# FitzHugh-Nagumo RK4 integration with tanh coupling, then attention and gated feed-forward

A Trainium2 kernel in raw Bass, and a series of changes to it. Each change is traced through the code, then its result is given.

The kernel runs T = 128 Runge-Kutta steps of four stages each. In every stage the scalar engine computes tanh of q, the tensor engine multiplies it by the coupling matrix with both split into fp16 high and low parts, and the vector engine forms the next q in add_coupling. The scalar, vector and tensor engines unroll eight steps per loop iteration, while the gpsimd engine feeds drive_now and saves trace one step at a time. Before the loop a max over the coupling matrix passes through two small tensor-engine operations to give the scale; after it come layer norm, causal attention, conditional attention and a gated feed-forward block, all through the eight PSUM banks. Counting semaphores order the engines, in the loop with waits on thresholds computed from the loop value.

## The inputs

The reference program's inputs, by name, type and shape:

~~~text
x: float32 [8, 128, 256]
cond_2048: float32 [8, 256]
L0_cond_coupling: float32 [256, 256]
L0_cond_bias: float32 [256]
L0_attn_qkv: float32 [256, 768]
L0_attn_o_proj: float32 [256, 256]
L0_attn_gamma: float32 [256]
L0_attn_beta: float32 [256]
L0_cond2_Wq: float32 [16, 128, 8]
L0_cond2_Wk: float32 [16, 128, 8]
L0_cond2_Wv: float32 [16, 128, 8]
L0_cond2_Wo: float32 [128, 128]
L0_ffn_w_gate_up: float32 [2048, 256]
L0_ffn_w_down: float32 [256, 1024]
~~~

## The kernel

This version passes the check below.

~~~python
from contextlib import ExitStack
import concourse.bass as bass
from concourse import mybir
P = 128
B, T, N = 8, 128, 256
NC = N // P
COLS = NC * B
TOK = B * T
HALF = 512
INTER = 1024
NJ = INTER // P
HEADS, DK = 16, 8
DT = 0.01
EPS_P = 0.08
ALPHA, BETA, CLAMP = 0.7, 0.8, 20.0
P_SHIFT = ALPHA / BETA
E2 = 0.5 * DT * EPS_P
LN_EPS = 1e-5
NEG = -1e30
UNROLL = 8
MASKED = -3e38
STEP = [0.5 * DT, 0.5 * DT, DT, DT / 6.0]
LINEAR = [0.5 * DT, 0.5 * DT, DT, 1.0 / 3.0 + DT / 6.0]
CUBIC = [0.5 * DT / 3.0, 0.5 * DT / 3.0, DT / 3.0, DT / 18.0]
ALU = mybir.AluOpType
ACT = mybir.ActivationFunctionType
F32 = mybir.dt.float32
F16 = mybir.dt.float16
U32 = mybir.dt.uint32
AX_X = mybir.AxisListType.X
EXPONENT = 0x7F800000
def fhn_attention_ffn(nc, x_feat, x_tok, cond_feat, cond_row, coupling_t, bias, wq_t, wk_t, wv_t,
                      wo, gamma, beta, wq2_t, wk2_t, wv2_t, wo2, w_gate_up_t, w_down_t, out):
    with ExitStack() as ctx:
        def sb(name, shape, dt=F32):
            return ctx.enter_context(nc.sbuf_tensor(name, shape, dt))
        def sem(name):
            return ctx.enter_context(nc.semaphore(name))
        psum = ctx.enter_context(nc.psum_tensor("psum", [P, 8, HALF], F32))
        hid = sb("hid", [P, NJ, TOK])
        shared = hid[:, :, :].rearrange("p (a h) n -> p a (h n)", h=2)
        xf = shared[:, 0, :].rearrange("p (t c) -> p t c", c=COLS)
        qtok = shared[:, 1, :].rearrange("p (b n) -> p b n", b=B)
        xn = shared[:, 2, :].rearrange("p (b n) -> p b n", b=B)
        z = shared[:, 3, :].rearrange("p (c n) -> p c n", c=NC)
        xt = sb("xt", [P, B, N])
        cf = sb("cf", [P, COLS])
        ct = sb("ct", [P, NC, N])
        bias_sb = sb("bias_sb", [P, NC])
        wqt = sb("wqt", [P, NC, N])
        wkt = sb("wkt", [P, NC, N])
        wvt = sb("wvt", [P, NC, N])
        wo_sb = sb("wo_sb", [P, NC, N])
        gam = sb("gam", [P, NC])
        bet = sb("bet", [P, NC])
        hm = sb("hm", [P, B, N])
        wq2 = sb("wq2", [DK, P])
        wk2 = sb("wk2", [DK, P])
        wv2 = sb("wv2", [P, P])
        wo2_sb = sb("wo2_sb", [P, P])
        wgu = sb("wgu", [P, NC, 2 * INTER])
        wd = sb("wd", [P, NJ, N])
        ident = sb("ident", [P, P])
        causal = sb("causal", [P, T])
        cmax = sb("cmax", [P, 1])
        ones_row = sb("ones_row", [1, P])
        call = sb("call", [1, 1])
        cclip = sb("cclip", [1, 1])
        cpow = sb("cpow", [1, 2])
        cscale = sb("cscale", [P, 2])
        cscaled = sb("cscaled", [P, NC, N])
        c_hi = sb("c_hi", [P, NC, N], F16)
        c_lo = sb("c_lo", [P, NC, N], F16)
        gain = sb("gain", [P, 4])
        bias_d = sb("bias_d", [P, NC])
        drive = sb("drive", [P, T + 1, COLS])
        q = sb("q", [P, 4, COLS])
        qc = sb("qc", [P, COLS])
        p1 = sb("p1", [P, COLS])
        pu = sb("pu", [P, COLS])
        ps_ = sb("ps_", [P, COLS])
        p2 = sb("p2", [P, COLS])
        p3 = sb("p3", [P, COLS])
        p4 = sb("p4", [P, COLS])
        y = sb("y", [P, 4, COLS])
        g = sb("g", [P, 4, COLS])
        bq = sb("bq", [P, COLS])
        gp = sb("gp", [P, COLS])
        w = sb("w", [P, 4, COLS])
        drive_now = sb("drive_now", [P, COLS])
        r3 = sb("r3", [P, COLS])
        v1 = sb("v1", [P, COLS])
        v2 = sb("v2", [P, COLS])
        v3 = sb("v3", [P, COLS])
        s1 = sb("s1", [P, COLS])
        s2 = sb("s2", [P, COLS])
        u = sb("u", [P, 4, COLS])
        base = sb("base", [P, 4, COLS])
        th = psum[:, 2, 0:COLS]
        th_hi = sb("th_hi", [P, COLS], F16)
        th_lo = sb("th_lo", [P, COLS], F16)
        trace = sb("trace", [P, T, COLS])
        wqk = sb("wqk", [P, NC, N])
        wvo = sb("wvo", [P, NC, N])
        resid = sb("resid", [P, B, N])
        stats = sb("stats", [P, B, 6])
        mv = sb("mv", [P, B, 2])
        vare = sb("vare", [P, B])
        std = sb("std", [P, B])
        rstd = sb("rstd", [P, B])
        xnt = sb("xnt", [P, NC, TOK])
        vo = sb("vo", [P, B, N])
        sm = sb("sm", [P, B, T])
        nmax = sb("nmax", [P, B])
        ex = sb("ex", [P, B, T])
        rsum = sb("rsum", [P, B])
        rinv = sb("rinv", [P, B])
        ext = sb("ext", [P, B, T])
        x1 = sb("x1", [P, B, N])
        a2 = sb("a2", [P, P])
        wvo2 = sb("wvo2", [P, P])
        km = sb("km", [P, B, N])
        x1h = sb("x1h", [P, B, N])
        z2 = sb("z2", [P, B, N])
        vo2 = sb("vo2", [P, B, NC, P])
        sm2 = sb("sm2", [P, 2, NC, N])
        max2 = sb("max2", [P, B, NC])
        nmax2 = sb("nmax2", [P, B, NC])
        ex2 = sb("ex2", [P, 2, NC, N])
        sum2 = sb("sum2", [P, B, NC])
        inv2 = sb("inv2", [P, B, NC])
        r2 = sb("r2", [P, B, NC])
        ext2 = sb("ext2", [P, 2, NC, N])
        ht = xnt
        sg = sb("sg", [P, 2, HALF])
        yout = xt
        ct_in = sem("ct_in")
        cond_in = sem("cond_in")
        bias_in = sem("bias_in")
        xf_in = sem("xf_in")
        attn_in = sem("attn_in")
        xt_in = sem("xt_in")
        hm_in = sem("hm_in")
        w2_in = sem("w2_in")
        ffn_in = sem("ffn_in")
        zeroed = sem("zeroed")
        consts = sem("consts")
        cmax_done = sem("cmax_done")
        ones_done = sem("ones_done")
        cmax_row = sem("cmax_row")
        cpow_all = sem("cpow_all")
        cprep = sem("cprep")
        c_split = sem("c_split")
        bias_done = sem("bias_done")
        drive_done = sem("drive_done")
        gain_done = sem("gain_done")
        q_ready = [sem(f"q_ready{s}") for s in range(4)]
        clip_ready = sem("clip_ready")
        pu_ready = sem("pu_ready")
        hi_ready = [sem(f"hi_ready{s}") for s in range(4)]
        tanh_ready = [sem(f"tanh_ready{s}") for s in range(4)]
        lo_ready = [sem(f"lo_ready{s}") for s in range(4)]
        coupled = [sem(f"coupled{s}") for s in range(4)]
        w_ready = [sem(f"w_ready{s}") for s in range(4)]
        u_ready = [sem(f"u_ready{s}") for s in range(4)]
        base_ready = [sem(f"base_ready{s}") for s in range(4)]
        p_ready = [sem(f"p_ready{s}") for s in range(4)]
        gp_ready = sem("gp_ready")
        bq_ready = sem("bq_ready")
        drive_fed = sem("drive_fed")
        saved = sem("saved")
        folded = sem("folded")
        folded_out = sem("folded_out")
        km_done = sem("km_done")
        tq_ready = sem("tq_ready")
        tq_copied = sem("tq_copied")
        resid_done = sem("resid_done")
        stats_done = sem("stats_done")
        mv_done = sem("mv_done")
        var_done = sem("var_done")
        std_done = sem("std_done")
        rstd_done = sem("rstd_done")
        xn_done = sem("xn_done")
        xnt_psum = sem("xnt_psum")
        xnt_dve = sem("xnt_dve")
        xnt_act = sem("xnt_act")
        z_psum = sem("z_psum")
        z_dve = sem("z_dve")
        z_act = sem("z_act")
        vo_psum = sem("vo_psum")
        vo_dve = sem("vo_dve")
        vo_act = sem("vo_act")
        s_psum = sem("s_psum")
        sm_done = sem("sm_done")
        nmax_done = sem("nmax_done")
        ex_done = sem("ex_done")
        rinv_done = sem("rinv_done")
        ext_psum = sem("ext_psum")
        ext_dve = sem("ext_dve")
        ext_act = sem("ext_act")
        o_psum = sem("o_psum")
        x1_done = sem("x1_done")
        x1h_done = sem("x1h_done")
        z2_psum = sem("z2_psum")
        z2_dve = sem("z2_dve")
        z2_act = sem("z2_act")
        vo2_psum = sem("vo2_psum")
        vo2_dve = sem("vo2_dve")
        vo2_act = sem("vo2_act")
        s2_psum = sem("s2_psum")
        sm2_done = sem("sm2_done")
        nmax2_done = sem("nmax2_done")
        ex2_done = sem("ex2_done")
        inv2_done = sem("inv2_done")
        r2_done = sem("r2_done")
        ext2_psum = sem("ext2_psum")
        ext2_done = sem("ext2_done")
        h_psum = sem("h_psum")
        h_done = sem("h_done")
        gu_psum = sem("gu_psum")
        silu_done = sem("silu_done")
        hid_done = sem("hid_done")
        y_psum = sem("y_psum")
        y_done = sem("y_done")
        out_done = sem("out_done")
        block = ctx.enter_context(nc.Block())
        @block.sync
        def _(sp):
            sp.dma_start(ct[:, :, :], coupling_t).then_inc(ct_in, 16)
            sp.dma_start(cf[:, :], cond_feat).then_inc(cond_in, 16)
            sp.dma_start(bias_sb[:, :], bias).then_inc(bias_in, 16)
            sp.dma_start(xf[:, :, :], x_feat).then_inc(xf_in, 16)
            for dst, src in ((wqt, wq_t), (wkt, wk_t), (wvt, wv_t), (wo_sb, wo)):
                sp.dma_start(dst[:, :, :], src).then_inc(attn_in, 16)
            for dst, src in ((gam, gamma), (bet, beta)):
                sp.dma_start(dst[:, :], src).then_inc(attn_in, 16)
            sp.dma_start(wq2[:, :], wq2_t).then_inc(w2_in, 16)
            sp.dma_start(wk2[:, :], wk2_t).then_inc(w2_in, 16)
            sp.dma_start(wo2_sb[:, :], wo2).then_inc(w2_in, 16)
            for h in range(HEADS):
                sp.dma_start(wv2[h * DK:(h + 1) * DK, :], wv2_t).then_inc(w2_in, 16)
            sp.dma_start(hm[:, :, :].rearrange("p b n -> p (b n)"),
                         cond_row.partition_broadcast(P)).then_inc(hm_in, 16)
            sp.dma_start(xt[:, :, :], x_tok).then_inc(xt_in, 16)
            sp.dma_start(wgu[:, :, :], w_gate_up_t).then_inc(ffn_in, 16)
            sp.dma_start(wd[:, :, :], w_down_t).then_inc(ffn_in, 16)
            for b in range(B):
                sp.wait_ge(y_done, b + 1)
                sp.dma_start(out[b, :, :], yout[:, b, :]).then_inc(out_done, 16)
            sp.wait_ge(out_done, 16 * B)
        @block.gpsimd
        def _(pool):
            nc.gpsimd.memset(ident[:, :], 0.0).then_inc(zeroed, 1)
            nc.gpsimd.memset(causal[:, :], 0.0).then_inc(zeroed, 1)
            nc.gpsimd.memset(ones_row[:, :], 1.0).then_inc(ones_done, 1)
            pool.wait_ge(zeroed, 2)
            nc.gpsimd.affine_select(out=ident[:, :], in_=ident[:, :], compare_op=ALU.not_equal, fill=1.0,
                                    base=0, pattern=[[-1, P]], channel_multiplier=1).then_inc(consts, 1)
            nc.gpsimd.affine_select(out=causal[:, :], in_=causal[:, :], compare_op=ALU.is_ge, fill=MASKED,
                                    base=0, pattern=[[-1, T]], channel_multiplier=1).then_inc(consts, 1)
            pool.wait_ge(hm_in, 16)
            nc.gpsimd.tensor_scalar(km[:, :, :], hm[:, :, :], -1.0, 1.0, ALU.mult, ALU.add).then_inc(km_done, 1)
            pool.wait_ge(km_done, 1)
            nc.gpsimd.tensor_scalar(km[:, :, :], km[:, :, :], NEG, 1.0, ALU.mult, ALU.mult).then_inc(km_done, 1)
            pool.sem_inc(saved, 1)
            nc.gpsimd.memset(drive[:, T, :], 0.0).then_inc(drive_done, 1)
            pool.wait_ge(drive_done, 3)
            nc.gpsimd.tensor_copy(drive_now[:, :], drive[:, 0, :]).then_inc(drive_fed, 1)
            with pool.Fori(0, T) as t:
                pool.wait_ge(bq_ready, t + 1)
                nc.gpsimd.tensor_copy(drive_now[:, :], drive[:, bass.ds(t + 1, 1), :].rearrange("p a c -> p (a c)"))\
                    .then_inc(drive_fed, 1)
                pool.wait_ge(clip_ready, t + 2)
                nc.gpsimd.tensor_copy(trace[:, bass.ds(t, 1), :].rearrange("p a c -> p (a c)"),
                                      qc[:, :]).then_inc(saved, 1)
            pool.wait_ge(xt_in, 16)
            for i in range(4):
                pool.wait_ge(tq_copied, i + 1)
                nc.gpsimd.tensor_tensor(resid[:, 2 * i:2 * i + 2, :], xt[:, 2 * i:2 * i + 2, :],
                                        qtok[:, 2 * i:2 * i + 2, :], ALU.add).then_inc(resid_done, 1)
        @block.scalar
        def _(act):
            act.wait_ge(xf_in, 16)
            act.wait_ge(bias_done, 2)
            for c in range(NC):
                nc.scalar.activation(drive[:, 0:T, c * B:(c + 1) * B], xf[:, :, c * B:(c + 1) * B],
                                     ACT.Identity, bias=bias_d[:, c:c + 1],
                                     scale=0.5 * DT).then_inc(drive_done, 1)
            with act.Fori(0, T, UNROLL) as t0:
                count = [act.snap(t0 + k) for k in range(1, UNROLL + 1)]
                for now in count:
                    for s in range(4):
                        act.wait_ge(q_ready[s], now)
                        nc.scalar.activation(th_hi[:, :], q[:, s, :], ACT.Tanh).then_inc(hi_ready[s], 1)
                        nc.scalar.activation(th, q[:, s, :], ACT.Tanh).then_inc(tanh_ready[s], 1)
            for i in range(4):
                act.wait_ge(tq_ready, i + 1)
                nc.scalar.activation(qtok[:, 2 * i:2 * i + 2, :].rearrange("p a n -> p (a n)"),
                                     psum[:, i, :], ACT.Copy).then_inc(tq_copied, 1)
            act.wait_ge(var_done, 1)
            nc.scalar.activation(std[:, :], vare[:, :], ACT.Sqrt).then_inc(std_done, 1)
            act.wait_ge(attn_in, 16 * 6)
            for i in range(2):
                act.wait_ge(xnt_psum, i + 1)
                nc.scalar.activation(xnt[:, 1, i * HALF:(i + 1) * HALF], psum[:, 6 + i, :], ACT.Identity,
                                     bias=bet[:, 1:2], scale=gam[:, 1:2]).then_inc(xnt_act, 1)
            for i in range(2):
                act.wait_ge(z_psum, 2 * i + 2)
                nc.scalar.activation(z[:, 1, i * HALF:(i + 1) * HALF], psum[:, 2 + i, :],
                                     ACT.Copy).then_inc(z_act, 1)
            for i in range(2):
                act.wait_ge(vo_psum, 2 * i + 2)
                nc.scalar.activation(vo[:, 4 * i + 2:4 * i + 4, :].rearrange("p a n -> p (a n)"),
                                     psum[:, 5 + 2 * i, :], ACT.Copy).then_inc(vo_act, 1)
            for b in range(B):
                act.wait_ge(nmax_done, b // 4 + 1)
                nc.scalar.activation(ex[:, b, :], sm[:, b, :], ACT.Exp, bias=nmax[:, b:b + 1],
                                     accum_out=rsum[:, b:b + 1]).then_inc(ex_done, 1)
            act.wait_ge(ext_psum, 2)
            nc.scalar.activation(ext[:, 4:8, :].rearrange("p a n -> p (a n)"), psum[:, 3, :],
                                 ACT.Copy).then_inc(ext_act, 1)
            for i in range(4):
                act.wait_ge(z2_psum, i + 1)
                nc.scalar.activation(z2[:, 2 * i:2 * i + 2, :].rearrange("p a n -> p (a n)"),
                                     psum[:, i, :], ACT.Copy).then_inc(z2_act, 1)
            for i in range(4):
                act.wait_ge(vo2_psum, i + 1)
                nc.scalar.activation(vo2[:, 2 * i:2 * i + 2, :, :].rearrange("p a c n -> p (a c n)"),
                                     psum[:, 4 + i, :], ACT.Copy).then_inc(vo2_act, 1)
            for b in range(B):
                act.wait_ge(nmax2_done, b + 1)
                if b >= 2:
                    act.wait_ge(ext2_psum, b - 1)
                for c in range(NC):
                    nc.scalar.activation(ex2[:, b % 2, c, :], sm2[:, b % 2, c, :], ACT.Exp,
                                         bias=nmax2[:, b, c:c + 1],
                                         accum_out=sum2[:, b, c:c + 1]).then_inc(ex2_done, 1)
            for n in range(2 * NJ):
                act.wait_ge(gu_psum, n + 1)
                if n >= 2:
                    act.wait_ge(hid_done, n - 1)
                nc.scalar.activation(sg[:, n % 2, :], psum[:, 4 + 2 * (n % 2), :], ACT.Silu).then_inc(silu_done, 1)
        @block.vector
        def _(dve):
            stt = nc.vector.scalar_tensor_tensor
            dve.wait_ge(ct_in, 16)
            nc.vector.reduce_max(cmax[:, :], ct[:, :, :].rearrange("p c n -> p (c n)"), AX_X,
                                 apply_absolute_value=True).then_inc(cmax_done, 1)
            dve.wait_ge(bias_in, 16)
            nc.vector.tensor_scalar(bias_d[:, :], bias_sb[:, :], -P_SHIFT, 0.5 * DT, ALU.add,
                                    ALU.mult).then_inc(bias_done, 2)
            dve.wait_ge(cmax_row, 1)
            nc.vector.reduce_max(call[:, :], psum[0:1, 3, 0:P], AX_X).then_inc(cprep, 1)
            dve.wait_ge(cprep, 1)
            nc.vector.tensor_scalar(cclip[:, :], call[:, :], 2.0 ** -100, None, ALU.max).then_inc(cprep, 1)
            dve.wait_ge(cprep, 2)
            nc.vector.tensor_scalar(cpow[:, 0:1].bitcast(U32), cclip[:, :].bitcast(U32), EXPONENT, None,
                                    ALU.bitwise_and).then_inc(cprep, 1)
            nc.vector.tensor_scalar(cpow[:, 1:2].bitcast(U32), cclip[:, :].bitcast(U32), EXPONENT, EXPONENT,
                                    ALU.bitwise_and, ALU.bitwise_xor).then_inc(cprep, 1)
            dve.wait_ge(cpow_all, 1)
            nc.vector.tensor_copy(cscale[:, :], psum[:, 4, 0:2]).then_inc(cprep, 1)
            dve.wait_ge(cprep, 5)
            nc.vector.tensor_scalar(cscaled[:, :, :], ct[:, :, :], cscale[:, 1:2], 2.0 ** 12, ALU.mult,
                                    ALU.mult).then_inc(cprep, 1)
            for s in range(4):
                nc.vector.tensor_scalar(gain[:, s:s + 1], cscale[:, 0:1], STEP[s] * 2.0 ** -13, None,
                                        ALU.mult).then_inc(gain_done, 1)
            dve.wait_ge(cprep, 6)
            nc.vector.tensor_copy(c_hi[:, :, :], cscaled[:, :, :]).then_inc(cprep, 1)
            dve.wait_ge(cprep, 7)
            nc.vector.tensor_tensor(c_lo[:, :, :], cscaled[:, :, :], c_hi[:, :, :],
                                    ALU.subtract).then_inc(c_split, 1)
            dve.wait_ge(cond_in, 16)
            nc.vector.tensor_scalar(p1[:, :], cf[:, :], -P_SHIFT, None, ALU.add).then_inc(p_ready[0], 1)
            nc.vector.tensor_copy(qc[:, :], cf[:, :]).then_inc(clip_ready, 1)
            dve.sem_inc(pu_ready, 1)
            nc.vector.tensor_copy(q[:, 0, :], cf[:, :]).then_inc(q_ready[0], 1)
            dve.wait_ge(gain_done, 4)
            dve.wait_ge(drive_fed, 1)
            def axpy(dst, a, scalar, b, op1=ALU.add):
                return stt(out=dst, in0=a, scalar=scalar, in1=b, op0=ALU.mult, op1=op1)
            def square(s, qs):
                return stt(out=w[:, s, :], in0=qs, scalar=CUBIC[s], in1=qs, op0=ALU.mult,
                           op1=ALU.mult).then_inc(w_ready[s], 1)
            def cubic(s, qs, now):
                dve.wait_ge(w_ready[s], now)
                stt(out=u[:, s, :], in0=w[:, s, :], scalar=LINEAR[s], in1=qs, op0=ALU.subtract,
                    op1=ALU.mult).then_inc(u_ready[s], 1)
            def split_tanh(s, now):
                dve.wait_ge(tanh_ready[s], now)
                nc.vector.tensor_tensor(th_lo[:, :], th, th_hi[:, :], ALU.subtract).then_inc(lo_ready[s], 1)
            def sum_base(s, now):
                dve.wait_ge(u_ready[s], now)
                axpy(base[:, s, :], g[:, s, :], 1.0 / 3.0 if s == 3 else 1.0, u[:, s, :],
                     ALU.subtract).then_inc(base_ready[s], 1)
            def add_coupling(s, now):
                dve.wait_ge(coupled[s], now)
                stt(out=q[:, (s + 1) % 4, :].rearrange("p (c b) -> p c b", c=NC), in0=psum[:, 0:NC, 0:B],
                    scalar=gain[:, s:s + 1], in1=base[:, s, :].rearrange("p (c b) -> p c b", c=NC),
                    op0=ALU.mult, op1=ALU.add).then_inc(q_ready[(s + 1) % 4], 1)
            def stage_one_inputs(now):
                dve.wait_ge(p_ready[0], now)
                axpy(gp[:, :], p1[:, :], -0.5 * DT, drive_now[:, :]).then_inc(gp_ready, 1)
                dve.wait_ge(clip_ready, now)
                square(0, qc[:, :])
                dve.wait_ge(gp_ready, now)
                nc.vector.tensor_tensor(g[:, 0, :], gp[:, :], qc[:, :], ALU.add)
            with dve.Fori(0, T, UNROLL) as t0:
                count = [dve.snap(t0 + k) for k in range(1, UNROLL + 2)]
                for now, after in zip(count, count[1:]):
                    stage_one_inputs(now)
                    split_tanh(0, now)
                    cubic(0, qc[:, :], now)
                    axpy(y[:, 0, :], p1[:, :], -BETA, qc[:, :])
                    sum_base(0, now)
                    dve.wait_ge(base_ready[0], now)
                    nc.vector.tensor_tensor(bq[:, :], qc[:, :], drive_now[:, :], ALU.add).then_inc(bq_ready, 1)
                    add_coupling(0, now)
                    axpy(p2[:, :], y[:, 0, :], E2, p1[:, :])
                    dve.wait_ge(q_ready[1], now)
                    square(1, q[:, 1, :])
                    axpy(g[:, 1, :], y[:, 0, :], -0.5 * DT * E2, g[:, 0, :])
                    axpy(v1[:, :], qc[:, :], -2.0, bq[:, :])
                    cubic(1, q[:, 1, :], now)
                    split_tanh(1, now)
                    axpy(y[:, 1, :], p2[:, :], -BETA, q[:, 1, :])
                    sum_base(1, now)
                    axpy(r3[:, :], bq[:, :], 2.0, qc[:, :], ALU.subtract)
                    dve.wait_ge(base_ready[1], now)
                    nc.vector.tensor_tensor(v2[:, :], v1[:, :], q[:, 1, :], ALU.add)
                    add_coupling(1, now)
                    axpy(p3[:, :], y[:, 1, :], E2, p1[:, :]).then_inc(p_ready[2], 1)
                    dve.wait_ge(q_ready[2], now)
                    square(2, q[:, 2, :])
                    axpy(s1[:, :], y[:, 1, :], 2.0, y[:, 0, :])
                    dve.wait_ge(p_ready[2], now)
                    axpy(g[:, 2, :], p3[:, :], -DT, r3[:, :])
                    cubic(2, q[:, 2, :], now)
                    split_tanh(2, now)
                    dve.wait_ge(drive_fed, after)
                    axpy(y[:, 2, :], p3[:, :], -BETA, q[:, 2, :])
                    sum_base(2, now)
                    dve.wait_ge(base_ready[2], now)
                    axpy(v3[:, :], q[:, 2, :], 2.0, v2[:, :])
                    add_coupling(2, now)
                    axpy(s2[:, :], y[:, 2, :], 2.0, s1[:, :])
                    axpy(p4[:, :], y[:, 2, :], 2.0 * E2, p1[:, :]).then_inc(p_ready[3], 1)
                    dve.wait_ge(q_ready[3], now)
                    square(3, q[:, 3, :])
                    dve.wait_ge(p_ready[3], now)
                    axpy(g[:, 3, :], p4[:, :], -0.5 * DT, v3[:, :])
                    cubic(3, q[:, 3, :], now)
                    split_tanh(3, now)
                    axpy(ps_[:, :], s2[:, :], DT * EPS_P / 6.0, p1[:, :])
                    dve.wait_ge(saved, now)
                    axpy(y[:, 3, :], p4[:, :], -BETA, q[:, 3, :])
                    sum_base(3, now)
                    dve.wait_ge(base_ready[3], now)
                    axpy(pu[:, :], y[:, 3, :], DT * EPS_P / 6.0, ps_[:, :]).then_inc(pu_ready, 1)
                    add_coupling(3, now)
                    dve.wait_ge(pu_ready, after)
                    nc.vector.tensor_scalar(p1[:, :], pu[:, :], -CLAMP - P_SHIFT, CLAMP - P_SHIFT, ALU.max,
                                            ALU.min).then_inc(p_ready[0], 1)
                    dve.wait_ge(q_ready[0], after)
                    nc.vector.tensor_scalar(qc[:, :], q[:, 0, :], -CLAMP, CLAMP, ALU.max,
                                            ALU.min).then_inc(clip_ready, 1)
            dve.wait_ge(folded, 1)
            nc.vector.tensor_copy(wqk[:, :, :].rearrange("p c n -> p (c n)"), psum[:, 4, :]).then_inc(folded_out, 1)
            nc.vector.tensor_copy(wvo[:, :, :].rearrange("p c n -> p (c n)"), psum[:, 5, :]).then_inc(folded_out, 1)
            nc.vector.tensor_scalar(a2[:, :], psum[:, 6, 0:P], DK ** -0.5, None, ALU.mult)
            nc.vector.tensor_copy(wvo2[:, :], psum[:, 6, P:2 * P]).then_inc(folded_out, 1)
            for b in range(B):
                dve.wait_ge(tq_copied, b // 2 + 1)
                nc.vector.bn_stats(stats[:, b, :], qtok[:, b, :]).then_inc(stats_done, 1)
            for b in range(B):
                dve.wait_ge(stats_done, b + 1)
                nc.vector.bn_aggr(mv[:, b, :], stats[:, b, :]).then_inc(mv_done, 1)
            dve.wait_ge(mv_done, B)
            nc.vector.tensor_scalar(vare[:, :], mv[:, :, 1], LN_EPS, None, ALU.add).then_inc(var_done, 1)
            dve.wait_ge(std_done, 1)
            nc.vector.reciprocal(rstd[:, :], std[:, :]).then_inc(rstd_done, 1)
            dve.wait_ge(rstd_done, 1)
            for b in range(B):
                nc.vector.tensor_scalar(xn[:, b, :], qtok[:, b, :], mv[:, b, 0:1], rstd[:, b:b + 1],
                                        ALU.subtract, ALU.mult).then_inc(xn_done, 1)
            dve.wait_ge(attn_in, 16 * 6)
            for i in range(2):
                dve.wait_ge(xnt_psum, i + 1)
                nc.vector.tensor_scalar(xnt[:, 0, i * HALF:(i + 1) * HALF], psum[:, 4 + i, :], gam[:, 0:1],
                                        bet[:, 0:1], ALU.mult, ALU.add).then_inc(xnt_dve, 1)
            for i in range(2):
                dve.wait_ge(z_psum, 2 * i + 1)
                nc.vector.tensor_copy(z[:, 0, i * HALF:(i + 1) * HALF], psum[:, i, :]).then_inc(z_dve, 1)
            for i in range(2):
                dve.wait_ge(vo_psum, 2 * i + 1)
                nc.vector.tensor_copy(vo[:, 4 * i:4 * i + 2, :].rearrange("p a n -> p (a n)"),
                                      psum[:, 4 + 2 * i, :]).then_inc(vo_dve, 1)
            dve.wait_ge(consts, 2)
            for i in range(2):
                dve.wait_ge(s_psum, i + 1)
                stt(out=sm[:, 4 * i:4 * i + 4, :], in0=psum[:, i, :].rearrange("p (a n) -> p a n", a=4),
                    scalar=float(N) ** -0.5, in1=causal[:, None, :].to_broadcast([P, 4, T]), op0=ALU.mult,
                    op1=ALU.add).then_inc(sm_done, 1)
                dve.wait_ge(sm_done, i + 1)
                nc.vector.tensor_reduce(nmax[:, 4 * i:4 * i + 4], sm[:, 4 * i:4 * i + 4, :], AX_X, ALU.max,
                                        negate=True).then_inc(nmax_done, 1)
            dve.wait_ge(ex_done, B)
            nc.vector.reciprocal(rinv[:, :], rsum[:, :]).then_inc(rinv_done, 1)
            dve.wait_ge(ext_psum, 1)
            nc.vector.tensor_copy(ext[:, 0:4, :].rearrange("p a n -> p (a n)"), psum[:, 2, :]).then_inc(ext_dve, 1)
            dve.wait_ge(rinv_done, 1)
            dve.wait_ge(resid_done, 4)
            for b in range(B):
                dve.wait_ge(o_psum, b // 2 + 1)
                stt(out=x1[:, b, :], in0=psum[:, 4 + b // 2, (b % 2) * N:(b % 2 + 1) * N], scalar=rinv[:, b:b + 1],
                    in1=resid[:, b, :], op0=ALU.mult, op1=ALU.add).then_inc(x1_done, 1)
            dve.wait_ge(hm_in, 16)
            for b in range(B):
                dve.wait_ge(x1_done, b + 1)
                nc.vector.tensor_tensor(x1h[:, b, :], x1[:, b, :], hm[:, b, :], ALU.mult).then_inc(x1h_done, 1)
            dve.wait_ge(km_done, 2)
            def masked_max(b):
                dve.wait_ge(s2_psum, b + 1)
                if b >= 2:
                    dve.wait_ge(ex2_done, 2 * (b - 1))
                for c in range(NC):
                    nc.vector.tensor_tensor_reduce(out=sm2[:, b % 2, c, :], in0=psum[:, b % 2, c * N:(c + 1) * N],
                                                   in1=km[:, b, :], scale=1.0, scalar=MASKED, op0=ALU.add,
                                                   op1=ALU.max, accum_out=max2[:, b, c:c + 1]).then_inc(sm2_done, 1)
                dve.wait_ge(sm2_done, 2 * (b + 1))
                nc.vector.tensor_scalar(nmax2[:, b, :], max2[:, b, :], -1.0, None, ALU.mult).then_inc(nmax2_done, 1)
            def turned(b):
                dve.wait_ge(ext2_psum, b + 1)
                nc.vector.tensor_copy(ext2[:, b % 2, :, :].rearrange("p c n -> p (c n)"),
                                      psum[:, 2, :]).then_inc(ext2_done, 1)
                nc.vector.reciprocal(inv2[:, b, :], sum2[:, b, :]).then_inc(inv2_done, 1)
                dve.wait_ge(inv2_done, b + 1)
                nc.vector.tensor_tensor(r2[:, b, :], inv2[:, b, :],
                                        cf[:, :].rearrange("p (c b) -> p b c", c=NC)[:, b, :],
                                        ALU.mult).then_inc(r2_done, 1)
            def weighed(b):
                dve.wait_ge(h_psum, b + 1)
                dve.wait_ge(r2_done, b + 1)
                nc.vector.tensor_tensor(ht[:, :, b * P:(b + 1) * P],
                                        psum[:, 3, 0:2 * P].rearrange("p (c e) -> p c e", c=NC),
                                        r2[:, b, :, None].to_broadcast([P, NC, P]), ALU.mult).then_inc(h_done, 1)
            def gated(n):
                dve.wait_ge(silu_done, n + 1)
                j, half = n % NJ, n // NJ
                nc.vector.tensor_tensor(hid[:, j, half * HALF:(half + 1) * HALF], sg[:, n % 2, :],
                                        psum[:, 5 + 2 * (n % 2), :], ALU.mult).then_inc(hid_done, 1)
            def finish(b):
                dve.wait_ge(y_psum, b // 2 + 1)
                nc.vector.tensor_tensor(yout[:, b, :], psum[:, b // 2, (b % 2) * N:(b % 2 + 1) * N],
                                        x1[:, b, :], ALU.add).then_inc(y_done, 1)
            masked_max(0)
            masked_max(1)
            for b in range(B):
                turned(b)
                if b + 2 < B:
                    masked_max(b + 2)
                weighed(b)
            for half in range(2):
                for j in range(NJ):
                    gated(half * NJ + j)
                for b in range(4 * half, 4 * half + 4):
                    finish(b)
        @block.tensor
        def _(pe):
            mm = nc.tensor.matmul
            pe.wait_ge(consts, 1)
            pe.wait_ge(cmax_done, 1)
            nc.tensor.transpose(psum[0:1, 3, 0:P], cmax[:, :], ident[:, :]).then_inc(cmax_row, 1)
            pe.wait_ge(ones_done, 1)
            pe.wait_ge(cprep, 4)
            mm(psum[:, 4, 0:2], ones_row[:, :], cpow[:, :], start=True, stop=True).then_inc(cpow_all, 1)
            pe.wait_ge(c_split, 1)
            def couple(m, part, th_part, start, stop):
                for k in range(NC):
                    last = mm(psum[:, m, 0:B], part[:, k, m * P:(m + 1) * P], th_part[:, k * B:(k + 1) * B],
                              start=(start and k == 0), stop=(stop and k == NC - 1))
                return last
            with pe.Fori(0, T, UNROLL) as t0:
                count = [pe.snap(t0 + k) for k in range(1, UNROLL + 1)]
                for now in count:
                    for s in range(4):
                        pe.wait_ge(hi_ready[s], now)
                        for m in range(NC):
                            couple(m, c_hi, th_hi, True, False)
                            couple(m, c_lo, th_hi, False, False)
                        pe.wait_ge(lo_ready[s], now)
                        for m in range(NC):
                            last = couple(m, c_hi, th_lo, False, True)
                        last.then_inc(coupled[s], 1)
            pe.wait_ge(consts, 1)
            pe.wait_ge(saved, T + 1)
            pe.wait_ge(q_ready[0], T + 1)
            for b in range(B):
                for c in range(NC):
                    last = nc.tensor.transpose(psum[:, b // 2, (b % 2) * N + c * P:(b % 2) * N + (c + 1) * P],
                                               trace[:, :, c * B + b], ident[:, :])
                if b % 2:
                    last.then_inc(tq_ready, 1)
            pe.wait_ge(attn_in, 16 * 6)
            for i, (left, right) in enumerate(((wqt, wkt), (wvt, wo_sb))):
                for m in range(NC):
                    for k in range(NC):
                        last = mm(psum[:, 4 + i, m * N:(m + 1) * N], left[:, k, m * P:(m + 1) * P], right[:, k, :],
                                  start=(k == 0), stop=(k == NC - 1))
            pe.wait_ge(w2_in, 16 * (3 + HEADS))
            mm(psum[:, 6, 0:P], wq2[:, :], wk2[:, :], start=True, stop=True)
            mm(psum[:, 6, P:2 * P], wv2[:, :], wo2_sb[:, :], start=True, stop=True).then_inc(folded, 1)
            pe.wait_ge(folded_out, 3)
            for b in range(B):
                pe.wait_ge(xn_done, b + 1)
                for c in range(NC):
                    last = nc.tensor.transpose(psum[:, 4 + 2 * c + b // 4, (b % 4) * P:(b % 4 + 1) * P],
                                               xn[:, b, c * P:(c + 1) * P], ident[:, :])
                if b % 4 == 3:
                    last.then_inc(xnt_psum, 1)
            pe.wait_ge(tq_copied, 4)
            for i in range(2):
                pe.wait_ge(xnt_dve, i + 1)
                pe.wait_ge(xnt_act, i + 1)
                for m in range(NC):
                    for k in range(NC):
                        last = mm(psum[:, 2 * m + i, :], wqk[:, k, m * P:(m + 1) * P],
                                  xnt[:, k, i * HALF:(i + 1) * HALF], start=(k == 0), stop=(k == NC - 1))
                    last.then_inc(z_psum, 1)
            for b in range(B):
                for k in range(NC):
                    last = mm(psum[:, 4 + b // 2, (b % 2) * N:(b % 2 + 1) * N], xnt[:, k, b * P:(b + 1) * P],
                              wvo[:, k, :], start=(k == 0), stop=(k == NC - 1))
                if b % 2:
                    last.then_inc(vo_psum, 1)
            pe.wait_ge(z_dve, 2)
            pe.wait_ge(z_act, 2)
            for b in range(B):
                for k in range(NC):
                    last = mm(psum[:, b // 4, (b % 4) * T:(b % 4 + 1) * T], z[:, k, b * P:(b + 1) * P],
                              xnt[:, k, b * P:(b + 1) * P], start=(k == 0), stop=(k == NC - 1))
                if b % 4 == 3:
                    last.then_inc(s_psum, 1)
            for b in range(B):
                pe.wait_ge(ex_done, b + 1)
                last = nc.tensor.transpose(psum[:, 2 + b // 4, (b % 4) * T:(b % 4 + 1) * T], ex[:, b, :], ident[:, :])
                if b % 4 == 3:
                    last.then_inc(ext_psum, 1)
            pe.wait_ge(vo_dve, 2)
            pe.wait_ge(vo_act, 2)
            for b in range(B):
                if b % 4 == 0:
                    pe.wait_ge((ext_dve, ext_act)[b // 4], 1)
                last = mm(psum[:, 4 + b // 2, (b % 2) * N:(b % 2 + 1) * N], ext[:, b, :], vo[:, b, :],
                          start=True, stop=True)
                if b % 2:
                    last.then_inc(o_psum, 1)
            pe.wait_ge(sm_done, 2)
            for i in range(4):
                pe.wait_ge(x1_done, 2 * i + 2)
                mm(psum[:, i, :], a2[:, :], x1[:, 2 * i:2 * i + 2, :].rearrange("p a n -> p (a n)"),
                   start=True, stop=True).then_inc(z2_psum, 1)
            pe.wait_ge(x1_done, B)
            for b in range(B):
                for c in range(NC):
                    last = mm(psum[:, 4 + b // 2, (b % 2) * N + c * P:(b % 2) * N + (c + 1) * P],
                              x1[:, b, c * P:(c + 1) * P], wvo2[:, :], start=True, stop=True)
                if b % 2:
                    last.then_inc(vo2_psum, 1)
            def scores2(b):
                if b == 0:
                    pe.wait_ge(z2_act, 4)
                else:
                    pe.wait_ge(sm2_done, max(2 * (b - 1), 0))
                pe.wait_ge(x1h_done, b + 1)
                for c in range(NC):
                    last = mm(psum[:, b % 2, c * N:(c + 1) * N], z2[:, b, c * P:(c + 1) * P], x1h[:, b, :],
                              start=True, stop=True)
                last.then_inc(s2_psum, 1)
            def turn2(b):
                pe.wait_ge(ex2_done, 2 * b + 2)
                if b >= 1:
                    pe.wait_ge(ext2_done, b)
                for c in range(NC):
                    for k in range(NC):
                        last = nc.tensor.transpose(psum[:, 2, k * N + c * P:k * N + (c + 1) * P],
                                                   ex2[:, b % 2, c, k * P:(k + 1) * P], ident[:, :])
                last.then_inc(ext2_psum, 1)
            def weigh2(b):
                pe.wait_ge(ext2_done, b + 1)
                if b == 0:
                    pe.wait_ge(vo2_act, 4)
                else:
                    pe.wait_ge(h_done, b)
                for c in range(NC):
                    for k in range(NC):
                        last = mm(psum[:, 3, c * P:(c + 1) * P], ext2[:, b % 2, k, c * P:(c + 1) * P],
                                  vo2[:, b, k, :], start=(k == 0), stop=(k == NC - 1))
                last.then_inc(h_psum, 1)
            scores2(0)
            scores2(1)
            for b in range(B):
                turn2(b)
                if b + 2 < B:
                    scores2(b + 2)
                weigh2(b)
            pe.wait_ge(ffn_in, 32)
            pe.wait_ge(h_done, B)
            for half in range(2):
                for j in range(NJ):
                    n = half * NJ + j
                    if n >= 2:
                        pe.wait_ge(hid_done, n - 1)
                    for gu in range(2):
                        for k in range(NC):
                            last = mm(psum[:, 4 + 2 * (n % 2) + gu, :],
                                      wgu[:, k, gu * INTER + j * P:gu * INTER + (j + 1) * P],
                                      ht[:, k, half * HALF:(half + 1) * HALF],
                                      start=(k == 0), stop=(k == NC - 1))
                    last.then_inc(gu_psum, 1)
                pe.wait_ge(hid_done, NJ * (half + 1))
                for b in range(4 * half, 4 * half + 4):
                    for j in range(NJ):
                        last = mm(psum[:, b // 2, (b % 2) * N:(b % 2 + 1) * N], hid[:, j, b * P:(b + 1) * P],
                                  wd[:, j, :], start=(j == 0), stop=(j == NJ - 1))
                    if b % 2:
                        last.then_inc(y_psum, 1)
def kernel(x, cond_2048, L0_cond_coupling, L0_cond_bias, L0_attn_qkv, L0_attn_o_proj, L0_attn_gamma,
           L0_attn_beta, L0_cond2_Wq, L0_cond2_Wk, L0_cond2_Wv, L0_cond2_Wo, L0_ffn_w_gate_up, L0_ffn_w_down):
    import numpy as np
    import concourse.bacc as bacc
    from concourse.bass_utils import run_bass_kernel_spmd
    def chunks(a):
        a = np.asarray(a)
        a = a.reshape(a.shape[0] // P, P, *a.shape[1:])
        return np.ascontiguousarray(np.moveaxis(a, 0, 1))
    x = np.asarray(x)
    cond = np.asarray(cond_2048)
    qkv = np.asarray(L0_attn_qkv)
    arrays = {
        "x_feat": np.ascontiguousarray(x.reshape(B, T, NC, P).transpose(3, 1, 2, 0).reshape(P, T, COLS)),
        "x_tok": np.ascontiguousarray(x.transpose(1, 0, 2)),
        "cond_feat": np.ascontiguousarray(cond.reshape(B, NC, P).transpose(2, 1, 0).reshape(P, COLS)),
        "cond_row": np.ascontiguousarray(cond.reshape(B * N)),
        "coupling_t": chunks(np.asarray(L0_cond_coupling).T),
        "bias": chunks(L0_cond_bias),
        "wq_t": chunks(qkv[:, 0:N].T),
        "wk_t": chunks(qkv[:, N:2 * N].T),
        "wv_t": chunks(qkv[:, 2 * N:3 * N].T),
        "wo": chunks(L0_attn_o_proj),
        "gamma": chunks(L0_attn_gamma),
        "beta": chunks(L0_attn_beta),
        "wq2_t": np.ascontiguousarray(np.asarray(L0_cond2_Wq)[1].T),
        "wk2_t": np.ascontiguousarray(np.asarray(L0_cond2_Wk)[1].T),
        "wv2_t": np.ascontiguousarray(np.asarray(L0_cond2_Wv)[1].T),
        "wo2": np.ascontiguousarray(np.asarray(L0_cond2_Wo)),
        "w_gate_up_t": chunks(np.asarray(L0_ffn_w_gate_up).T),
        "w_down_t": chunks(np.asarray(L0_ffn_w_down).T),
    }
    nc = bacc.Bacc("TRN2", target_bir_lowering=False, num_devices=1)
    args = [nc.dram_tensor(f"in_{k}", a.shape, mybir.dt.from_np(a.dtype), kind="ExternalInput").ap()
            for k, a in arrays.items()]
    out = nc.dram_tensor("out_y", (B, T, N), F32, kind="ExternalOutput").ap()
    fhn_attention_ffn(nc, *args, out)
    result = run_bass_kernel_spmd(nc, [{f"in_{k}": a for k, a in arrays.items()}], core_ids=[0])
    return result.results[0]["out_y"]
~~~

## The check

Each version is built for the chip and then run in the instruction-level simulator with its race detector on. The run must end, and the outputs must be finite and agree with the reference within bounds. A version can fail by a data race (a PSUM bank conflict among them), a semaphore race, a deadlock, NaN or inf, wrong values, a read of memory that it has not written, or a refusal by the build. The simulator fills memory that was never written with NaN and refuses most reads of bytes that still belong to an earlier tile.

## Change 1, to the kernel above

~~~diff
--- before.py
+++ after.py
@@ -569,30 +569,22 @@
         @block.tensor
         def _(pe):
             mm = nc.tensor.matmul
-            pe.wait_ge(consts, 1)
-            pe.wait_ge(cmax_done, 1)
-            nc.tensor.transpose(psum[0:1, 3, 0:P], cmax[:, :], ident[:, :]).then_inc(cmax_row, 1)
-            pe.wait_ge(ones_done, 1)
-            pe.wait_ge(cprep, 4)
-            mm(psum[:, 4, 0:2], ones_row[:, :], cpow[:, :], start=True, stop=True).then_inc(cpow_all, 1)
             pe.wait_ge(c_split, 1)
             def couple(m, part, th_part, start, stop):
                 for k in range(NC):
                     last = mm(psum[:, m, 0:B], part[:, k, m * P:(m + 1) * P], th_part[:, k * B:(k + 1) * B],
                               start=(start and k == 0), stop=(stop and k == NC - 1))
                 return last
-            with pe.Fori(0, T, UNROLL) as t0:
-                count = [pe.snap(t0 + k) for k in range(1, UNROLL + 1)]
-                for now in count:
-                    for s in range(4):
-                        pe.wait_ge(hi_ready[s], now)
-                        for m in range(NC):
-                            couple(m, c_hi, th_hi, True, False)
-                            couple(m, c_lo, th_hi, False, False)
-                        pe.wait_ge(lo_ready[s], now)
-                        for m in range(NC):
-                            last = couple(m, c_hi, th_lo, False, True)
-                        last.then_inc(coupled[s], 1)
+            with pe.Fori(0, T) as t:
+                for s in range(4):
+                    pe.wait_ge(hi_ready[s], t + 1)
+                    for m in range(NC):
+                        couple(m, c_hi, th_hi, True, False)
+                        couple(m, c_lo, th_hi, False, False)
+                    pe.wait_ge(lo_ready[s], t + 1)
+                    for m in range(NC):
+                        last = couple(m, c_hi, th_lo, False, True)
+                    last.then_inc(coupled[s], 1)
             pe.wait_ge(consts, 1)
             pe.wait_ge(saved, T + 1)
             pe.wait_ge(q_ready[0], T + 1)
~~~

The change rolls the tensor engine's coupling loop from eight steps per iteration to one with thresholds of t + 1, and drops the cmax transpose and the ones_row matmul before it. Two things are to be checked: whether t + 1 names the same counts of hi_ready and lo_ready as now did, and whether every wait on cmax_row and cpow_all is met by an increment.

`count` held t0 + 1 to t0 + 8 with t0 = 0, 8, ..., 120, so `now` ran from 1 to 128. The new `pe.Fori(0, T)` gives t = 0 to 127, so `t + 1` also runs from 1 to 128, and the gpsimd loop already waits in this form with `pool.wait_ge(bq_ready, t + 1)`. The thresholds on hi_ready and lo_ready are unchanged.

The vector engine waits at `dve.wait_ge(cmax_row, 1)` and further down at `dve.wait_ge(cpow_all, 1)`. The only `.then_inc(cmax_row, 1)` stood on the deleted transpose, and the only `.then_inc(cpow_all, 1)` on the deleted matmul, so both semaphores stay at 0.

The vector queue therefore stops at cmax_row, the earlier of the two. Behind it lie the increments of cprep, c_split and q_ready[0]. The tensor engine stands at `pe.wait_ge(c_split, 1)`, the scalar engine fills drive and then stands at q_ready[0] >= 1, gpsimd stands at bq_ready >= 1, and sync at y_done >= 1. No engine is left that can raise any of these counts: the kernel deadlocks.

Verdict: it deadlocks.

Result: the version deadlocked.

~~~text
DeadlockException: Deadlock detected!
simulate(): machine quiescent with 25 timeline(s) still parked — deadlock:
  core 0 I-1347: parked on SemWait { wait: SyncWait { sync_type: semaphore, id: 116, ant_name: Some("c_split"), wait_mode: sem_ge_imm, wait_value: Some(1), wait_reg: None }, receive_overhead_ns: 12 }
  core 0 I-172: parked on SemWait { wait: SyncWait { sync_type: semaphore, id: 120, ant_name: Some("q_ready0"), wait_mode: sem_ge_reg, wait_value: None, wait_reg: Some("Activation_tmp_169") }, receive_overhead_ns: 8 }
  core 0 I-173: parked on DeviceAcquire { device: Engine { engine: Activation, component: WAIT_STAGE }, role: OTHER, parts: DeviceParts { mask: 65535, mode: 0 } }
[cut]
~~~

## Change 2, to the kernel above

~~~diff
--- before.py
+++ after.py
@@ -97,6 +97,8 @@
         u = sb("u", [P, 4, COLS])
         base = sb("base", [P, 4, COLS])
         th = psum[:, 2, 0:COLS]
+        q_act = psum[:, 3, 0:COLS]
+        coupling_sum = psum[:, :, :].rearrange("p (s b) n -> p s b n", s=2)
         th_hi = sb("th_hi", [P, COLS], F16)
         th_lo = sb("th_lo", [P, COLS], F16)
         trace = sb("trace", [P, T, COLS])
@@ -155,6 +157,7 @@
         drive_done = sem("drive_done")
         gain_done = sem("gain_done")
         q_ready = [sem(f"q_ready{s}") for s in range(4)]
+        act_ready = [sem(f"act_ready{s}") for s in range(4)]
         clip_ready = sem("clip_ready")
         pu_ready = sem("pu_ready")
         hi_ready = [sem(f"hi_ready{s}") for s in range(4)]
@@ -290,9 +293,9 @@
                 count = [act.snap(t0 + k) for k in range(1, UNROLL + 1)]
                 for now in count:
                     for s in range(4):
-                        act.wait_ge(q_ready[s], now)
-                        nc.scalar.activation(th_hi[:, :], q[:, s, :], ACT.Tanh).then_inc(hi_ready[s], 1)
-                        nc.scalar.activation(th, q[:, s, :], ACT.Tanh).then_inc(tanh_ready[s], 1)
+                        act.wait_ge(act_ready[s], now)
+                        nc.scalar.activation(th_hi[:, :], q_act, ACT.Tanh).then_inc(hi_ready[s], 1)
+                        nc.scalar.activation(th, q_act, ACT.Tanh).then_inc(tanh_ready[s], 1)
             for i in range(4):
                 act.wait_ge(tq_ready, i + 1)
                 nc.scalar.activation(qtok[:, 2 * i:2 * i + 2, :].rearrange("p a n -> p (a n)"),
@@ -396,9 +399,10 @@
                      ALU.subtract).then_inc(base_ready[s], 1)
             def add_coupling(s, now):
                 dve.wait_ge(coupled[s], now)
-                stt(out=q[:, (s + 1) % 4, :].rearrange("p (c b) -> p c b", c=NC), in0=psum[:, 0:NC, 0:B],
-                    scalar=gain[:, s:s + 1], in1=base[:, s, :].rearrange("p (c b) -> p c b", c=NC),
-                    op0=ALU.mult, op1=ALU.add).then_inc(q_ready[(s + 1) % 4], 1)
+                for dst, ready in ((q_act, act_ready[(s + 1) % 4]), (q[:, (s + 1) % 4, :], q_ready[(s + 1) % 4])):
+                    stt(out=dst.rearrange("p (c b) -> p c b", c=NC), in0=coupling_sum[:, s % 2, 0:NC, 0:B],
+                        scalar=gain[:, s:s + 1], in1=base[:, s, :].rearrange("p (c b) -> p c b", c=NC),
+                        op0=ALU.mult, op1=ALU.add).then_inc(ready, 1)
             def stage_one_inputs(now):
                 dve.wait_ge(p_ready[0], now)
                 axpy(gp[:, :], p1[:, :], -0.5 * DT, drive_now[:, :]).then_inc(gp_ready, 1)
@@ -576,9 +580,9 @@
             pe.wait_ge(cprep, 4)
             mm(psum[:, 4, 0:2], ones_row[:, :], cpow[:, :], start=True, stop=True).then_inc(cpow_all, 1)
             pe.wait_ge(c_split, 1)
-            def couple(m, part, th_part, start, stop):
+            def couple(s, m, part, th_part, start, stop):
                 for k in range(NC):
-                    last = mm(psum[:, m, 0:B], part[:, k, m * P:(m + 1) * P], th_part[:, k * B:(k + 1) * B],
+                    last = mm(coupling_sum[:, s % 2, m, 0:B], part[:, k, m * P:(m + 1) * P], th_part[:, k * B:(k + 1) * B],
                               start=(start and k == 0), stop=(stop and k == NC - 1))
                 return last
             with pe.Fori(0, T, UNROLL) as t0:
@@ -587,11 +591,11 @@
                     for s in range(4):
                         pe.wait_ge(hi_ready[s], now)
                         for m in range(NC):
-                            couple(m, c_hi, th_hi, True, False)
-                            couple(m, c_lo, th_hi, False, False)
+                            couple(s, m, c_hi, th_hi, True, False)
+                            couple(s, m, c_lo, th_hi, False, False)
                         pe.wait_ge(lo_ready[s], now)
                         for m in range(NC):
-                            last = couple(m, c_hi, th_lo, False, True)
+                            last = couple(s, m, c_hi, th_lo, False, True)
                         last.then_inc(coupled[s], 1)
             pe.wait_ge(consts, 1)
             pe.wait_ge(saved, T + 1)
~~~

The change has the scalar engine read its tanh input from q_act in PSUM under act_ready, has add_coupling write q_act and q, and alternates the coupling sums between two pairs of banks. Two things are to be checked: whether act_ready[0] and q_act are supplied for the first stage of the first step, and whether coupling_sum[:, s % 2] is rewritten only after both add_coupling reads of it.

The scalar engine's first wait in the loop is `act.wait_ge(act_ready[s], now)` with s = 0 and now = 1. Before the loop the vector engine still runs `nc.vector.tensor_copy(q[:, 0, :], cf[:, :]).then_inc(q_ready[0], 1)`, which fills q and raises q_ready[0]. Nothing there copies cf into q_act or raises act_ready[0]. The only increment of act_ready[0] is in add_coupling(3), at the end of a step.

That closes a circle in step 1. The scalar engine holds at act_ready[0] = 0 and issues no tanh, so hi_ready[0] and tanh_ready[0] stay at 0. The tensor engine waits for hi_ready[0] >= 1. The vector engine passes stage_one_inputs and stops in split_tanh(0) at tanh_ready[0] >= 1, long before add_coupling(3).

The banks are in order: halves 0 and 1 are banks 0-1 and 4-5. Stage s + 2 rewrites a half behind hi_ready, which follows add_coupling(s + 1), and the vector engine reaches that only after waiting for q_ready[s + 1], raised by the second read. The deadlock comes from the missing seed.

Verdict: it deadlocks.

Result: the version deadlocked.

~~~text
DeadlockException: Deadlock detected!
simulate(): machine quiescent with 60 timeline(s) still parked — deadlock:
  core 0 I-1392: parked on DeviceAcquire { device: Engine { engine: PE, component: WAIT_STAGE }, role: OTHER, parts: DeviceParts { mask: 65535, mode: 0 } }
  core 0 I-1392: parked on SemWait { wait: SyncWait { sync_type: semaphore, id: 130, ant_name: Some("hi_ready0"), wait_mode: sem_ge_reg, wait_value: None, wait_reg: Some("PE_tmp_1389") }, receive_overhead_ns: 29 }
  core 0 I-1393: parked on DeviceAcquire { device: Engine { engine: PE, component: WAIT_STAGE }, role: OTHER, parts: DeviceParts { mask: 65535, mode: 0 } }
  core 0 I-1394: parked on DeviceAcquire { device: Engine { engine: PE, component: WAIT_STAGE }, role: OTHER, parts: DeviceParts { mask: 65535, mode: 0 } }
[cut]
~~~

## Change 3, to the kernel above

~~~diff
--- before.py
+++ after.py
@@ -97,6 +97,8 @@
         u = sb("u", [P, 4, COLS])
         base = sb("base", [P, 4, COLS])
         th = psum[:, 2, 0:COLS]
+        q_act = psum[:, 3, 0:COLS]
+        coupling_sum = psum[:, :, :].rearrange("p (s b) n -> p s b n", s=2)
         th_hi = sb("th_hi", [P, COLS], F16)
         th_lo = sb("th_lo", [P, COLS], F16)
         trace = sb("trace", [P, T, COLS])
@@ -155,6 +157,7 @@
         drive_done = sem("drive_done")
         gain_done = sem("gain_done")
         q_ready = [sem(f"q_ready{s}") for s in range(4)]
+        act_ready = [sem(f"act_ready{s}") for s in range(4)]
         clip_ready = sem("clip_ready")
         pu_ready = sem("pu_ready")
         hi_ready = [sem(f"hi_ready{s}") for s in range(4)]
@@ -290,9 +293,9 @@
                 count = [act.snap(t0 + k) for k in range(1, UNROLL + 1)]
                 for now in count:
                     for s in range(4):
-                        act.wait_ge(q_ready[s], now)
-                        nc.scalar.activation(th_hi[:, :], q[:, s, :], ACT.Tanh).then_inc(hi_ready[s], 1)
-                        nc.scalar.activation(th, q[:, s, :], ACT.Tanh).then_inc(tanh_ready[s], 1)
+                        act.wait_ge(act_ready[s], now)
+                        nc.scalar.activation(th_hi[:, :], q_act, ACT.Tanh).then_inc(hi_ready[s], 1)
+                        nc.scalar.activation(th, q_act, ACT.Tanh).then_inc(tanh_ready[s], 1)
             for i in range(4):
                 act.wait_ge(tq_ready, i + 1)
                 nc.scalar.activation(qtok[:, 2 * i:2 * i + 2, :].rearrange("p a n -> p (a n)"),
@@ -375,7 +378,8 @@
             nc.vector.tensor_scalar(p1[:, :], cf[:, :], -P_SHIFT, None, ALU.add).then_inc(p_ready[0], 1)
             nc.vector.tensor_copy(qc[:, :], cf[:, :]).then_inc(clip_ready, 1)
             dve.sem_inc(pu_ready, 1)
-            nc.vector.tensor_copy(q[:, 0, :], cf[:, :]).then_inc(q_ready[0], 1)
+            nc.vector.tensor_copy(q_act, cf[:, :]).then_inc(act_ready[0], 1)
+            dve.sem_inc(q_ready[0], 1)
             dve.wait_ge(gain_done, 4)
             dve.wait_ge(drive_fed, 1)
             def axpy(dst, a, scalar, b, op1=ALU.add):
@@ -396,9 +400,10 @@
                      ALU.subtract).then_inc(base_ready[s], 1)
             def add_coupling(s, now):
                 dve.wait_ge(coupled[s], now)
-                stt(out=q[:, (s + 1) % 4, :].rearrange("p (c b) -> p c b", c=NC), in0=psum[:, 0:NC, 0:B],
-                    scalar=gain[:, s:s + 1], in1=base[:, s, :].rearrange("p (c b) -> p c b", c=NC),
-                    op0=ALU.mult, op1=ALU.add).then_inc(q_ready[(s + 1) % 4], 1)
+                for dst, ready in ((q_act, act_ready[(s + 1) % 4]), (q[:, (s + 1) % 4, :], q_ready[(s + 1) % 4])):
+                    stt(out=dst.rearrange("p (c b) -> p c b", c=NC), in0=coupling_sum[:, s % 2, 0:NC, 0:B],
+                        scalar=gain[:, s:s + 1], in1=base[:, s, :].rearrange("p (c b) -> p c b", c=NC),
+                        op0=ALU.mult, op1=ALU.add).then_inc(ready, 1)
             def stage_one_inputs(now):
                 dve.wait_ge(p_ready[0], now)
                 axpy(gp[:, :], p1[:, :], -0.5 * DT, drive_now[:, :]).then_inc(gp_ready, 1)
@@ -576,9 +581,9 @@
             pe.wait_ge(cprep, 4)
             mm(psum[:, 4, 0:2], ones_row[:, :], cpow[:, :], start=True, stop=True).then_inc(cpow_all, 1)
             pe.wait_ge(c_split, 1)
-            def couple(m, part, th_part, start, stop):
+            def couple(s, m, part, th_part, start, stop):
                 for k in range(NC):
-                    last = mm(psum[:, m, 0:B], part[:, k, m * P:(m + 1) * P], th_part[:, k * B:(k + 1) * B],
+                    last = mm(coupling_sum[:, s % 2, m, 0:B], part[:, k, m * P:(m + 1) * P], th_part[:, k * B:(k + 1) * B],
                               start=(start and k == 0), stop=(stop and k == NC - 1))
                 return last
             with pe.Fori(0, T, UNROLL) as t0:
@@ -587,11 +592,11 @@
                     for s in range(4):
                         pe.wait_ge(hi_ready[s], now)
                         for m in range(NC):
-                            couple(m, c_hi, th_hi, True, False)
-                            couple(m, c_lo, th_hi, False, False)
+                            couple(s, m, c_hi, th_hi, True, False)
+                            couple(s, m, c_lo, th_hi, False, False)
                         pe.wait_ge(lo_ready[s], now)
                         for m in range(NC):
-                            last = couple(m, c_hi, th_lo, False, True)
+                            last = couple(s, m, c_hi, th_lo, False, True)
                         last.then_inc(coupled[s], 1)
             pe.wait_ge(consts, 1)
             pe.wait_ge(saved, T + 1)
~~~

The change moves the tanh input to q_act in PSUM under act_ready, seeds it from cf in place of q[:, 0, :], and alternates coupling sums between two bank pairs. Two things are to be checked: whether each coupling_sum half is rewritten only after both add_coupling reads, and whether q[:, 0, :] is read only after add_coupling writes it, given the bare sem_inc on q_ready[0].

coupling_sum splits the eight banks into two groups of four, so half 0 uses banks 0 and 1 and half 1 banks 4 and 5; th is bank 2 and q_act bank 3. Stage s + 2 is the next writer of stage s's half. Its first matmul waits for hi_ready, whose tanh waits for act_ready, which add_coupling of stage s + 1 raises. Before that call the vector engine waits for q_ready of stage s + 1, raised by the second read, and in split_tanh for tanh_ready, which follows the first read through act_ready. Stages wrap into the next step by `dve.wait_ge(q_ready[0], after)`. Both reads precede each rewrite.

The two tanh activations now read only q_act, seeded by a tensor_copy that itself raises act_ready[0] to 1. add_coupling(s) overwrites q_act only after split_tanh(s) has waited for tanh_ready[s], which the second tanh raises. The sole reader of q[:, 0, :] is the clamp into qc, behind `dve.wait_ge(q_ready[0], after)`. In step 1 `after` is 2: the bare sem_inc supplies 1, and the stt of add_coupling(3) that writes q[:, 0, :] supplies the other. In step 128 the count is 129, which is also the tensor engine's T + 1. No read precedes its write.

Verdict: it passes the check.

Result: the version passed the check.

## Change 4, on top of change 3

~~~diff
--- before.py
+++ after.py
@@ -293,9 +293,9 @@
                 count = [act.snap(t0 + k) for k in range(1, UNROLL + 1)]
                 for now in count:
                     for s in range(4):
-                        act.wait_ge(act_ready[s], now)
-                        nc.scalar.activation(th_hi[:, :], q_act, ACT.Tanh).then_inc(hi_ready[s], 1)
-                        nc.scalar.activation(th, q_act, ACT.Tanh).then_inc(tanh_ready[s], 1)
+                        act.wait_ge(q_ready[s], now)
+                        nc.scalar.activation(th_hi[:, :], q[:, s, :], ACT.Tanh).then_inc(hi_ready[s], 1)
+                        nc.scalar.activation(th, q[:, s, :], ACT.Tanh).then_inc(tanh_ready[s], 1)
             for i in range(4):
                 act.wait_ge(tq_ready, i + 1)
                 nc.scalar.activation(qtok[:, 2 * i:2 * i + 2, :].rearrange("p a n -> p (a n)"),
~~~

The change returns the scalar engine's two tanh activations to reading q[:, s, :] after q_ready[s], and leaves the writes of q_act and act_ready in place. Two things are to be checked: whether q[:, 0, :] holds the initial state when q_ready[0] first reaches 1, and whether add_coupling's last write of q_act is ordered before the transposes that reuse PSUM bank 3.

In the version it starts from, the seed before the loop is `nc.vector.tensor_copy(q_act, cf[:, :]).then_inc(act_ready[0], 1)`, followed by `dve.sem_inc(q_ready[0], 1)`. That increment has no write of q behind it; the only writer of q[:, 0, :] is add_coupling(3), at the end of a step. The scalar engine now waits for q_ready[0] >= 1 in step 1, which the bare increment meets, and then runs Tanh on `q[:, s, :]` with s = 0. Slot 0 of q has never been written, so this read takes uninitialized SBUF. The values of cf do not reach the first tanh.

The last write of q_act is the first stt of add_coupling(3) in step 128. The stt into q, the p1 clamp and the qc clamp follow it on the vector queue, which the PSUM page of the Trainium skill calls strict FIFO, and the qc clamp waits for q_ready[0] at 129, raised by the stt into q. The qc clamp raises clip_ready to 129, gpsimd then raises saved to 129, and the transposes wait for `saved, T + 1`. Bank 3 is ordered; the fault is the first tanh's read of q.

Verdict: it reads memory that it has not written, or goes out of bounds.

Result: the version read memory that it had not written, or went out of bounds.

~~~text
RuntimeError: Attempt to read data for sbuf tensor q (id: 38) accessed memory that's uninitialized
~~~
